# A change to a kernel

A Trainium2 kernel in raw Bass. Each change is traced through the code before it is run; then its result is given, and at the end why.

## The inputs

From the reference program:

~~~python
kernel_name = 'mk_adaln_d1_jaxref_r4_3edea1'
~~~

The reference program's inputs, by name, type and shape:

~~~text
L0_attn_x: float32 [8, 1024, 256]
L0_attn_Wq: float32 [256, 256]
L0_attn_bq: float32 [256]
L0_attn_Wk: float32 [256, 256]
L0_attn_bk: float32 [256]
L0_attn_Wv: float32 [256, 256]
L0_attn_bv: float32 [256]
L0_attn_Wp: float32 [256, 256]
L0_attn_bp: float32 [256]
L0_ffn_wqkv: float32 [2, 256, 1536]
L0_ffn_q_scale: float32 [2, 64]
L0_ffn_k_scale: float32 [2, 64]
L0_ffn_wo: float32 [2, 512, 256]
L0_ffn_ln_g: float32 [2, 256]
L0_ffn_ln_b: float32 [2, 256]
L0_ffn_w1: float32 [2, 256, 1364]
L0_ffn_b1: float32 [2, 1364]
L0_ffn_w2: float32 [2, 682, 256]
L0_ffn_b2: float32 [2, 256]
L0_c: float32 [8, 256]
L0_wmod: float32 [256, 1536]
~~~

## The kernel

This version passes the check below. Parts that the changes do not touch are left out, as marked.

~~~python
from contextlib import ExitStack
import numpy as np
import concourse.bass as bass
from concourse import mybir
F32 = mybir.dt.float32
F32R = mybir.dt.float32r
BF16 = mybir.dt.bfloat16
I32 = mybir.dt.int32
ALU = mybir.AluOpType
ACT = mybir.ActivationFunctionType
AX = mybir.AxisListType
P = 128
B, T, C = 8, 1024, 256
TB = T // P
CK = C // P
# ... lines 16 to 49 left out
    def __init__(self, nc, ctx):
        self.nc, self.ctx, self.all, self.signals = nc, ctx, [], []
# ... lines 52 to 54 left out
def prime(nc, signals):
    with nc.Block() as block:
        @block.sync
        def _(sp):
            for s in signals[0::NENG]:
                sp.sem_inc(s.sem, s.at(0, 0))
        @block.gpsimd
        def _(pool):
            for s in signals[1::NENG]:
                pool.sem_inc(s.sem, s.at(0, 0))
        @block.scalar
        def _(act):
            for s in signals[2::NENG]:
                act.sem_inc(s.sem, s.at(0, 0))
        @block.tensor
        def _(pe):
            for s in signals[3::NENG]:
                pe.sem_inc(s.sem, s.at(0, 0))
        @block.vector
        def _(dve):
            for s in signals[4::NENG]:
                dve.sem_inc(s.sem, s.at(0, 0))
class Signal:
    def __init__(self, sems, nc, name, per, by=1):
        self.sem, self.per, self.by, self.seen = sems.enter_context(nc.semaphore(name)), per, by, 0
        sems.signals.append(self)
    def at(self, i, n):
        return i * (self.per * self.by) + ((self.per + n) * self.by + 1)
    def before(self, i, n):
        return self.at(i, n - self.per)
class Chain(Signal):
    def start(self, eng, i):
        self.eng, self.i, self.seen = eng, i, 0
# ... lines 88 to 99 left out
    chain.step(eng.scalar_tensor_tensor(out=tmp, in0=tmp, scalar=-0.5, in1=v, op0=ALU.mult, op1=ALU.mult))
    return eng.scalar_tensor_tensor(out=y, in0=tmp, scalar=1.5, in1=y, op0=ALU.add, op1=ALU.mult)
# ... lines 102 to 119 left out
        exp_done = sems.enter_context(nc.semaphore("m_exp_done"))
# ... lines 121 to 125 left out
        stored = sems.enter_context(nc.semaphore("m_stored"))
# ... lines 127 to 202 left out
MATRICES = (0, CK, 1, CK + 1)
# ... lines 204 to 223 left out
    closing = [x for g, n in later_groups for x in step_fills(g, n, 0, "closing")]
# ... lines 225 to 227 left out
ORDERS = fill_orders()
SLOT_OF = {what: n % NSLOT for n, (what, _) in enumerate(ORDERS["body"])}
# ... lines 230 to 232 left out
    for what, _ in sorted(ORDERS["body"], key=lambda x: groups_first(x[0]) if x[0][0] in "su" else (0, ())):
# ... lines 234 to 237 left out
COUNT_OF, FILLS_OF = fill_counts()
def fills_before():
    before = {}
    for mode, order in ORDERS.items():
        last = {} if mode == "lead" else {SLOT_OF[what]: (what, at - 1) for what, at in ORDERS["body"]}
        for what, at in order:
# ... lines 244 to 246 left out
FILL_BEFORE = fills_before()
# ... lines 248 to 251 left out
        sig = lambda name, per, by=1: Signal(sems, nc, name, per, by)
        plain = lambda name: sems.enter_context(nc.semaphore(name))
# ... lines 254 to 283 left out
        e_t = sb("a_e_t", [P, 2, 4, 512])
# ... lines 285 to 295 left out
        const_made = plain("a_const_made")
        hi_split = plain("a_w_hi_split")
        lo_split = plain("a_w_lo_split")
# ... lines 299 to 309 left out
        full = {key: sig(f"a_{key[0]}_full{key[1]}", n) for key, n in FILLS_OF.items()}
        read = {key: sig(f"a_{key[0]}_read{key[1]}", n) for key, n in FILLS_OF.items()}
# ... lines 312 to 330 left out
        gated = sig("a_gated", 4)
# ... lines 332 to 340 left out
        f_stored = sig("a_f_stored", 1, 16)
# ... lines 342 to 366 left out
        rows_of = lambda dram, i: dram[i].rearrange("(t p) c -> p t c", p=P)
# ... lines 368 to 646 left out
                def read_of(what, a):
                    _, _, back, k = slot_of(what)
                    pe.wait_ge(back.sem, back.at(a, k + 1))
# ... lines 650 to 740 left out
                def meet_values(g, n, a):
                    half, s = STEPS1[n]
                    lo = max(512 * half, P * s) - 512 * half
                    for pair in range(2):
                        read_of(("s", g, n, pair), a)
                    if g == 0 and s % 2 == 0 and s >= 4 * half:
                        read_of(("v", s // 2), a)
                    if s == 0:
                        pe.wait_ge(out_read.sem, out_read.at(a, 2 * g + half))
                    for h in range(4):
                        mm = pe.matmul(outp[32 * h:32 * h + VW, lo:512], v_t[:, s, 4 * g + h, :],
                                       e_t[:, (g * NSTEP + n) % 2, h, 0:512 - lo],
                                       start=(s == 0), stop=(s == 4 * half + 3))
                    mm.then_inc(values_met.sem, 1)
# ... lines 755 to 1009 left out
NWIN = T // WIN
PAIRS = H2 // 2
NPP = NWIN * PAIRS
INNER = H2 * D2
HID = C * 4 * 2 // 3
HK = -(-HID // P)
# ... lines 1016 to 1019 left out
UNIT = 2
UT = UNIT * WIN
NU = NWIN // UNIT
FIRST = -6
TURN_LAG = 3
MEET_LAG = TURN_LAG + 1
OUT_LAG = MEET_LAG + 1
E_RING = TURN_LAG + 1
# ... lines 1028 to 1031 left out
    return [(0, w), (1, w - 1)] if w % K_RING == 0 else [(0, w - 1), (1, w)]
# ... lines 1033 to 1040 stand in the diff
    freqs = np.arange(T, dtype=f)[:, None] * (f(1.0) / f(10000.0) ** (half / f(D2)))[None, :]
# ... lines 1042 to 1045 left out
    rows = np.stack([cos * scale, sin * scale, cos / scale, sin / scale]).astype(f)
# ... lines 1047 to 1071 stand in the diff
        if pp % PAIRS == PAIRS - 1 and 0 <= (pp + 1) // PAIRS < NWIN:
            slots["t"].append(("kT", (pp + 1) // PAIRS))
# ... lines 1074 to 1078 left out
        for piece, u, m in sorted(MLP_AT.get(pp, ()), key=lambda x: x[0] == "hT"):
# ... lines 1080 to 1084 left out
        if 0 <= pp - MEET_LAG < NPP and (pp - MEET_LAG) % PAIRS == 0:
            slots["ot"].append(("oT", (pp - MEET_LAG) // PAIRS))
        if 0 <= pp - OUT_LAG < NPP and (pp - OUT_LAG) % PAIRS == PAIRS - 1:
# ... lines 1088 to 1093 stand in the diff
                final):
    with ExitStack() as ctx:
        sb = lambda name, shape, dt=F32: ctx.enter_context(nc.sbuf_tensor(f"{pre}_{name}", shape, dt))
        ps = lambda name, shape, dt=F32: ctx.enter_context(nc.psum_tensor(f"{pre}_{name}", shape, dt))
        sig = lambda name, per, by=1: Signal(sems, nc, f"{pre}_{name}", per, by)
        plain = lambda name: sems.enter_context(nc.semaphore(f"{pre}_{name}"))
        part = lambda name, shape: [sb(f"{name}_{x}", shape, F32R) for x in ("hi", "lo")]
        wqkv_p = part("wqkv", [P, CK, 3 * INNER])
        wo_p = part("wo", [P, PAIRS, C])
# ... lines 1103 to 1113 left out
        fl = sb("fl", [P, TB, C])
        fr = sb("fr", [P, TB, C])
        x1_l = sb("x1_l", [P, UNIT, C]) if final else None
        hs = sb("hs", [P, TB, P])
# ... lines 1118 to 1132 left out
        total = sb("total", [P, NPP, 2])
        share = sb("share", [P, NPP, 2])
        e = sb("e", [P, E_RING, 2, 2 * WIN])
        e_t = sb("e_t", [P, 2, 4, WIN])
        o_p = part("o", [P, PAIRS, WIN])
# ... lines 1138 to 1144 left out
        h_t = part("h_t", [P, CK, UT])
# ... lines 1146 to 1150 left out
        full = {n: sig(f"full_{n}", sum(1 for f in fills if f[0] != "oT")) for n, fills in FILLS.items()}
        read = {n: sig(f"read_{n}", len(fills)) for n, fills in FILLS.items()}
        const_made = plain("const_made")
        stage_zero = plain("stage_zero")
        raw_loaded = [plain(f"raw_loaded{n}") for n in range(7)]
        hi_split = plain("hi_split")
        lo_split = plain("lo_split")
# ... lines 1158 to 1163 stand in the diff
        f_hi = sig("f_hi", 4)
# ... lines 1165 to 1172 left out
        rotated = sig("rotated", NWIN)
        exp_done = sig("exp_done", NPP)
        q_hi = sig("q_hi", NWIN)
        k_hi = sig("k_hi", NWIN)
        share_done = sig("share_done", NPP)
        e_done = sig("e_done", NPP)
        pairs_met = sig("pairs_met", NPP)
        o_hi = sig("o_hi", NWIN)
        shifted = sig("shifted", 2 * NWIN - 1, 16)
        normed = sig("normed", NU)
        h_ready = sig("h_ready", 2 * NU)
        h_hi = sig("h_hi", NU)
        h_lo = sig("h_lo", NU)
        gelu_done = sig("gelu_done", HK * NU)
        multiplied = sig("multiplied", 2 * NU)
        hid_hi = sig("hid_hi", 2 * NU)
        hid_lo = sig("hid_lo", 2 * NU)
        b2_added = sig("b2_added", NU)
        gated = sig("gated", NU)
        finished = sig("finished", NU)
        f_stored = [sig(f"f_stored{u}", 1, 16) for u in range(NU)]
# ... lines 1194 to 1197 left out
        def loop(eng, body):
            if turns == 1:
                body(0)
            else:
                with eng.Fori(0, turns) as i:
                    body(i)
# ... lines 1204 to 1209 stand in the diff
        w1_raw = [x[:, 0:2 * HPAD].rearrange("p (a n) -> p a n", a=2) for x in (fr_flat, ag_flat)]
# ... lines 1211 to 1214 left out
        pieces = [(wqkv_raw[n], wqkv_p[0][:, n, :], wqkv_p[1][:, n, :]) for n in range(CK)]
        pieces += [(w1_raw[n], w1_p[0][:, n, :, :], w1_p[1][:, n, :, :]) for n in range(CK)]
        pieces += [(w2_tail, w2_p[0][:, HK - 1, :], w2_p[1][:, HK - 1, :]),
                   (wo_raw, wo_p[0][:, :, :], wo_p[1][:, :, :]),
                   (w2_raw, w2_p[0][:, 0:HK - 1, :], w2_p[1][:, 0:HK - 1, :])]
        W1_PIECE, TAIL_PIECE = CK, 2 * CK
# ... lines 1221 to 1227 stand in the diff
                sp.dma_start(wqkv_raw[n], wqkv[n * P:(n + 1) * P, :]).then_inc(raw_loaded[n], 16)
            for u in range(NU // 2):
                sp.dma_start(fl[:, blocks_of(u), :], rows_of(f_in, 0, u)).then_inc(f_loaded[u // 2].sem, 16)
# ... lines 1231 to 1237 left out
            sp.dma_start(w2_tail[0:HLAST, :], w2[(HK - 1) * P:HID, :]).then_inc(raw_loaded[TAIL_PIECE], 16)
            sp.dma_start(wo_raw, wo.rearrange("(k p) c -> p k c", p=P)).then_inc(raw_loaded[TAIL_PIECE + 1], 16)
            sp.dma_start(w2_raw, w2[0:(HK - 1) * P, :].rearrange("(k p) c -> p k c", p=P))\
              .then_inc(raw_loaded[TAIL_PIECE + 2], 16)
# ... lines 1242 to 1249 stand in the diff
                for a in range(2):
                    sp.dma_start(b1_c[:, a, 0:HK - 1], b1[a * HID:a * HID + (HK - 1) * P]
                                 .rearrange("(m p) -> p m", p=P)).then_inc(small_loaded, 16)
                    sp.dma_start(b1_c[0:HLAST, a, HK - 1:HK], b1[a * HID + (HK - 1) * P:(a + 1) * HID]
                                 .rearrange("(p m) -> p m", m=1)).then_inc(small_loaded, 16)
# ... lines 1255 to 1297 stand in the diff
                pool.memset(raw[:, :, HID:HPAD], 0.0).then_inc(stage_zero, 1)
            pool.memset(fr[:, TB - UNIT:TB, :], 0.0).then_inc(stage_zero, 1)
            pool.memset(hs[:, :, :], 0.0).then_inc(stage_zero, 1)
# ... lines 1301 to 1308 left out
            pool.affine_select(out=ident[:, :], in_=ident[:, :], compare_op=ALU.not_equal, fill=1.0, base=0,
                               pattern=[[-1, P]], channel_multiplier=1).then_inc(const_made, 1)
            m = mask[:, :, :].rearrange("p a (b n) -> p (a b) n", b=2)
            pool.affine_select(out=m[:, 0:4:3, :], in_=m[:, 0:4:3, :], compare_op=ALU.is_ge, fill=MASKED,
                               base=0, pattern=[[0, 2], [1, WIN]], channel_multiplier=-1).then_inc(const_made, 1)
# ... lines 1314 to 1319 stand in the diff
# ... lines 1320 to 1327 left out
            def body(i, closing=False):
# ... lines 1329 to 1333 left out
                def scale_k(w):
                    pool.wait_ge(summed_parts.sem, summed_parts.at(i, 2 * w + 2))
                    pool.wait_ge(inv_done.sem, inv_done.at(i, w + 1))
# ... lines 1337 to 1345 stand in the diff
                def piece_of_mlp(piece, u, m):
# ... lines 1347 to 1354 left out
# ... lines 1355 to 1361 stand in the diff
                        name, n, _ = FILL_AT[(piece, u, m)]
# ... lines 1363 to 1375 stand in the diff
                        if 0 <= pp - 1 < NPP:
# ... lines 1377 to 1383 left out
        def _(act):
# ... lines 1385 to 1387 left out
            act.wait_ge(const_made, n_const - 1)
# ... lines 1389 to 1397 stand in the diff
                    if what == "v":
                        if w >= 3:
                            act.wait_ge(pairs_met.sem, pairs_met.at(i, PAIRS * (w - 1)))
# ... lines 1401 to 1423 left out
                def exponentials(pp):
# ... lines 1425 to 1431 left out
                    ins.then_inc(exp_done.sem, 1)
                def inverse_root(done, k, seeded, out, src, log):
# ... lines 1434 to 1444 stand in the diff
                    if piece == "moments":
                        inverse_root(var_done, u + 2, rstd_seeded, rstd[:, :], var[:, :], var_log[:, :])
                    elif piece == "hT":
                        act.wait_ge(h_ready.sem, h_ready.at(i, 2 * (u + 2)))
                        act.activation(h_t[0][:, :, :], h_scaled[:, :, :], ACT.Copy).then_inc(h_hi.sem, 1)
# ... lines 1450 to 1456 stand in the diff
                        if m == HK - 1:
                            act.preload_act_table_set("natural_log_exp_and_others")
# ... lines 1459 to 1467 stand in the diff
                            for c in range(CK):
                                src, _ = wait_full(("fT", half, c))
                                act.activation(turned[0][:, c, 1 + 512 * half:513 + 512 * half], src[:, :], ACT.Copy)\
                                    .then_inc(f_hi.sem, 1)
# ... lines 1472 to 1477 stand in the diff
# ... lines 1478 to 1499 left out
                    for x in pieces_at(pp, closing):
                        if x[0] != "moments":
# ... lines 1502 to 1512 stand in the diff
                eng.activation(dst, src, ACT.Copy).then_inc(read[name].sem, 1)
            loop(act, body)
        @block.tensor
        def _(pe):
            pe.wait_ge(const_made, n_const - 1)
            def body(i, closing=False):
                def fill(what):
# ... lines 1520 to 1528 stand in the diff
                    return mm
                def turn_f(half):
                    pe.wait_ge(f_loaded[half].sem, f_loaded[half].at(i, 2))
# ... lines 1532 to 1560 left out
                def scores(pp):
# ... lines 1562 to 1566 left out
                    for j, (a, b) in enumerate(((0, 0), (1, 0), (0, 1))):
                        for hh, (slot, done) in enumerate(to):
                            rows = slice(D2 * hh, D2 * (hh + 1))
                            mm = pe.matmul(slot[:, lo:2 * WIN], q_p[a][rows, w % 2, p, :],
                                           k_p[b][rows, p, key_slots(w), :],
# ... lines 1572 to 1579 stand in the diff
                            at = (2 * hh + b) * WIN
# ... lines 1581 to 1592 stand in the diff
                            mm = pe.matmul(bank["ot"][D2 * hh:D2 * (hh + 1), p * WIN:(p + 1) * WIN],
# ... lines 1594 to 1601 stand in the diff
                                   p == 0, p == PAIRS - 1)
                    mm.then_inc(done, 1)
                def piece_of_mlp(piece, u, m):
                    if piece == "hT":
                        pe.wait_ge(normed.sem, normed.at(i, u + 2))
                        slot, done = fill((piece, u, m))
                        for c in range(CK):
                            for t in range(UNIT):
                                at = c * UT + t * P
# ... lines 1611 to 1618 stand in the diff
# ... lines 1619 to 1622 left out
                    elif piece == "w2":
                        slot, done = fill((piece, u, m))
# ... lines 1625 to 1640 stand in the diff
# ... lines 1641 to 1651 left out
                        if pp % PAIRS == 3 and 0 <= (pp + 1) // PAIRS < NWIN:
# ... lines 1653 to 1658 stand in the diff
        @block.vector
        def _(dve):
            for n, (raw, hi, lo) in enumerate(pieces):
                dve.wait_ge(hi_split, n + 1)
                dve.tensor_tensor(lo, raw, hi.bitcast(F32), ALU.subtract).then_inc(lo_split, 1)
            dve.wait_ge(const_made, n_const - 1)
# ... lines 1665 to 1673 stand in the diff
# ... lines 1674 to 1701 left out
                        dve.wait_ge(full["et"].sem, full["et"].at(i, k + 1))
# ... lines 1703 to 1719 left out
                def key_lo(w):
                    src, back = wait_full(("kT", w))
                    dve.wait_ge(k_hi.sem, k_hi.at(i, w + 1))
# ... lines 1723 to 1730 stand in the diff
                    if pp >= 2:
                        dve.wait_ge(pairs_met.sem, pairs_met.at(i, pp - 1))
                    lo = 1 if pp < PAIRS else 0
                    dve.tensor_copy(e_t[:, pp % 2, :, :].rearrange("p (h b) t -> p h b t", h=2)[:, :, lo:, :],
                                    src[:, :].rearrange("p (h b t) -> p h b t", h=2, b=2)[:, :, lo:, :])\
                        .then_inc(back, 1)
                def split_f(half):
                    for c in range(CK):
                        dve.wait_ge(f_hi.sem, f_hi.at(i, CK * half + c + 1))
                        name, _, _ = FILL_AT[("fT", half, c)]
# ... lines 1741 to 1762 stand in the diff
# ... lines 1763 to 1777 left out
                def piece_of_mlp(piece, u, m):
# ... lines 1779 to 1782 left out
                    elif piece == "hT":
                        src, back = wait_full((piece, u, m))
# ... lines 1785 to 1788 left out
# ... lines 1789 to 1797 stand in the diff
                            name, n, _ = FILL_AT[(piece, u, m)]
                            dve.wait_ge(read[name].sem, read[name].at(i, n + 1))
                            dve.sem_inc(multiplied.sem, 1)
                    elif piece == "w2":
                        src, back = wait_full((piece, u, m))
# ... lines 1803 to 1809 left out
                def late_pieces(pp):
# ... lines 1811 to 1817 stand in the diff
                        if pp == FIRST:
# ... lines 1819 to 1824 stand in the diff
                            shares(pp - 1)
                        if pp == 0:
                            dve.memset(var_tmp[:, 0:1], 0.0)
                        if 0 <= pp < NPP:
# ... lines 1829 to 1836 stand in the diff
# ... lines 1837 to 1842 left out
                    if not closing:
# ... lines 1844 to 1849 left out
                        if 0 <= pp - OUT_LAG < NPP and (pp - OUT_LAG) % PAIRS == PAIRS - 1:
# ... lines 1851 to 1858 stand in the diff
_INS = (["L0_attn_x", "L0_c", "L0_wmod"] + ["L0_attn_W" + n for n in "qkvp"] + ["L0_attn_b" + n for n in "qkvp"]
        + ["L0_ffn_" + n for n in ("wqkv", "q_scale", "k_scale", "wo", "ln_g", "ln_b", "w1", "b1", "w2", "b2")])
DEPTH = 2
def stage(nc, program, *args):
    with ExitStack() as ctx:
        sems = Semaphores(nc, ctx)
        program(nc, sems, *args)
        clear(nc, sems.all)
def build(nc, ins, tables, out, turns=B):
# ... lines 1868 to 1879 left out
        final = layer == DEPTH - 1
# ... lines 1881 to 1897 left out
~~~

## The check

Each version is built for the chip and then run in the instruction-level simulator with its race detector on. The run must end, and the outputs must be finite and agree with the reference within bounds. A version can fail by a data race, a semaphore race, a deadlock, NaN or inf, wrong values, a read of memory that it has not written, or a refusal by the build. The simulator fills memory that was never written with NaN and refuses most reads of bytes that still belong to an earlier tile. The race detector takes semaphore waits and drains, with what follows from them, as order. Queue order serves between TensorE's matmuls and transposes, except in the row-tile case below; on another engine it does not order a compute instruction's write after an earlier compute instruction's read, whatever the distance. It also counts as data races, when nothing orders them, two engines on one PSUM bank and 32-partition quadrant, reads included; two matmuls from different row tiles of one tiling mode into one bank and quadrant; and two Pool instructions in which different Q7 cores both read or both write the same 16 partitions, the cores being counted from each operand's start partition. A wait on an engine's compute instruction covers its earlier compute instructions. Most reads of SBUF or PSUM bytes last written under another tensor's name are refused, padding included.

## Change 1, to the kernel above

~~~diff
--- before.py
+++ after.py
@@ -1033,8 +1033,10 @@
 def key_slots(w):
     slots = [u % K_RING for _, u in key_blocks(w)]
     return slice(slots[0], slots[-1] + 1, max(slots[-1] - slots[0], 1))
-STEPS = NPP + OUT_LAG
-F_LATER = FIRST + 3
+SPAN = NPP - FIRST
+F_LATER = 2
+def carried(pp):
+    return pp + SPAN if pp + SPAN < NPP + OUT_LAG else None
 def rotary_tables():
     f = np.float32
     half = np.arange(0, D2, 2, dtype=f)
@@ -1047,25 +1049,34 @@
     return np.ascontiguousarray(rows.reshape(4, NWIN, P, D2).transpose(0, 2, 1, 3)).reshape(4, T, D2)
 def plan_mlp():
     plan = {}
-    put = lambda step, *piece: plan.setdefault(step, []).append(piece)
-    for u, s in ((-1, FIRST), (0, 13), (1, 21), (2, 29)):
+    put = lambda step, piece, u, m: plan.setdefault(step if step < NPP else step - SPAN, [])\
+        .append((piece, u if step < NPP else u - NU, m))
+    for u, s in ((-1, 1), (0, 13), (1, 21), (2, 29)):
         put(s, "moments", u, None)
         put(s + 1, "norm", u, None)
         put(s + 2, "hT", u, None)
         for m in range(HK):
             put(s + 3, "ag", u, m)
         put(s + 4, "product", u, None)
-        put(s + 5 + int(u < 0), "w2", u, None)
-    assert max(plan) < STEPS and sum(len(x) for x in plan.values()) == NU * (5 + HK)
+        put(s + 5, "w2", u, None)
+    assert max(plan) < NPP and sum(len(x) for x in plan.values()) == NU * (5 + HK)
     return plan
 MLP_AT = plan_mlp()
 def plan_fills():
     slots = {name: [] for name in ("p", "t", "s0", "s1", "et", "ot", "m0", "m1")}
     n_m = 0
-    for pp in range(FIRST, STEPS):
+    for pp in range(FIRST, NPP):
         if pp in (FIRST, F_LATER):
-            slots["et"].append(("fT", int(pp == F_LATER), 0))
-            slots["ot"].append(("fT", int(pp == F_LATER), 1))
+            for c, name in enumerate(("et", "ot") if pp == F_LATER else ("s0", "s1")):
+                slots[name].append(("fT", int(pp == F_LATER), c))
+        late = carried(pp)
+        if late is not None:
+            if late - TURN_LAG < NPP:
+                slots["et"].append(("et", late - TURN_LAG))
+            if late - MEET_LAG < NPP and (late - MEET_LAG) % PAIRS == 0:
+                slots["ot"].append(("oT", (late - MEET_LAG) // PAIRS))
+            if (late - OUT_LAG) % PAIRS == PAIRS - 1:
+                slots["t"].append(("wo", (late - OUT_LAG) // PAIRS))
         for what, step in (("q", -6), ("k", -5), ("v", 0)):
             if (pp - step) % PAIRS == 0 and 0 <= (pp - step) // PAIRS < NWIN:
                 slots["p"].append((what, (pp - step) // PAIRS))
@@ -1088,6 +1099,7 @@
             slots["t"].append(("wo", (pp - OUT_LAG) // PAIRS))
     return slots
 FILLS = plan_fills()
+LATE_FILLS = {("et", pp) for pp in range(NPP - TURN_LAG, NPP)} | {("oT", NWIN - 1), ("wo", NWIN - 2), ("wo", NWIN - 1)}
 FILL_AT = {f: (name, n, sum(1 for x in fills[:n] if x[0] != "oT"))
            for name, fills in FILLS.items() for n, f in enumerate(fills)}
 def layer_stage(nc, sems, pre, f_in, f_out, tables, wqkv, qs, ks, wo, lg, lb, w1, b1, w2, b2, mod_dram, x1_dram, turns,
@@ -1158,6 +1170,7 @@
         small_loaded = plain("small_loaded")
         tab_loaded = plain("tab_loaded")
         tab_made = plain("tab_made")
+        stores_met = plain("stores_met")
         f_loaded = [sig(f"f_loaded{half}", 2, 16) for half in range(2)]
         gate_loaded = sig("gate_loaded", 1, 16)
         x1_loaded = sig("x1_loaded", NU, 16)
@@ -1204,6 +1217,10 @@
             body(turns, closing=True)
         def pieces_at(pp, closing):
             return [x for x in MLP_AT.get(pp, ()) if x[1] < 0 or not closing]
+        def item_at(signal, i, n, ago):
+            return signal.at(i, n - ago * signal.per)
+        def fill_at(signal, i, n, what, ago):
+            return item_at(signal, i, n + 1, ago - int(what in LATE_FILLS))
         sample_before = lambda i, closing: turns - 1 if closing or turns == 1 else (i + (turns - 1)) % turns
         blocks_of = lambda u: slice(UNIT * (u % NU), UNIT * (u % NU) + UNIT)
         rows_of = lambda dram, i, u: dram[i, UT * (u % NU):UT * (u % NU + 1), :].rearrange("(t p) c -> p t c", p=P)
@@ -1221,7 +1238,7 @@
         n_loads = [2 if W1_PIECE <= n < TAIL_PIECE else 1 for n in range(len(pieces))]
         NSMALL = 2 + 4 + 1
         NTAB = 4 + 2
-        n_const = 8 + int(final)
+        n_const = 16 + int(final)
         @block.sync
         def _(sp):
             for n in range(CK):
@@ -1242,8 +1259,10 @@
             for n in range(4):
                 sp.dma_start(tab[:, n // 2, n % 2, :, :], tables[n].rearrange("(p w) d -> p w d", p=P))\
                   .then_inc(tab_loaded, 16)
-            for u in range(NU // 2, NU):
+            for u in range(NU // 2, NU - 1):
                 sp.dma_start(fl[:, blocks_of(u), :], rows_of(f_in, 0, u)).then_inc(f_loaded[u // 2].sem, 16)
+            if final:
+                sp.dma_start(x1_l[:, :, :], rows_of(x1_dram, turns - 1, -2)).then_inc(x1_loaded.sem, 16)
             with nc.allow_non_contiguous_dma(reason="vectors that go one value to a partition"):
                 sp.dma_start(ln_g[:, :], lg.rearrange("(k p) -> p k", p=P)).then_inc(small_loaded, 16)
                 sp.dma_start(ln_b[:, :], lb.rearrange("(k p) -> p k", p=P)).then_inc(small_loaded, 16)
@@ -1255,43 +1274,48 @@
             sp.dma_start(b2_r[:, 0, :], b2.partition_broadcast(P)).then_inc(small_loaded, 16)
             def body(i, closing=False):
                 before = sample_before(i, closing)
-                if final:
-                    sp.wait_ge(finished.sem, finished.before(i, NU))
-                    sp.dma_start(x1_l[:, :, :], rows_of(x1_dram, before, -1)).then_inc(x1_loaded.sem, 16)
-                for pp in range(FIRST, STEPS):
-                    if not closing and 0 <= pp - OUT_LAG < NPP and (pp - OUT_LAG) % PAIRS == PAIRS - 1:
+                def shift(w, ago):
+                    _, n, _ = FILL_AT[("wo", w)]
+                    sp.wait_ge(read["t"].sem, fill_at(read["t"], i, n, ("wo", w), ago))
+                    sp.dma_start(hs[1:P, w, :], fr[0:P - 1, w, P:C]).then_inc(shifted.sem, 16)
+                    if w + 1 < NWIN:
+                        sp.dma_start(hs[0:1, w + 1, :], fr[P - 1:P, w, P:C]).then_inc(shifted.sem, 16)
+                def load_unit(u, sample):
+                    sp.dma_start(fl[:, blocks_of(u), :], rows_of(f_in, sample, u)).then_inc(f_loaded[u // 2].sem, 16)
+                for pp in range(FIRST, NPP):
+                    late = carried(pp)
+                    if late is not None and (late - OUT_LAG) % PAIRS == PAIRS - 1:
+                        shift((late - OUT_LAG) // PAIRS, 1)
+                        if late == NPP + OUT_LAG - 1 and not closing:
+                            load_unit(NU - 1, i)
+                    if not closing and 0 <= pp - OUT_LAG and (pp - OUT_LAG) % PAIRS == PAIRS - 1:
                         w = (pp - OUT_LAG) // PAIRS
-                        _, n, _ = FILL_AT[("wo", w)]
-                        sp.wait_ge(read["t"].sem, read["t"].at(i, n + 1))
-                        sp.dma_start(hs[1:P, w, :], fr[0:P - 1, w, P:C]).then_inc(shifted.sem, 16)
-                        if w + 1 < NWIN:
-                            sp.dma_start(hs[0:1, w + 1, :], fr[P - 1:P, w, P:C]).then_inc(shifted.sem, 16)
+                        shift(w, 0)
                         if w % UNIT == UNIT - 1:
-                            u = w // UNIT
-                            nxt = 0 if turns == 1 else (i + 1) % turns
-                            sp.dma_start(fl[:, blocks_of(u), :], rows_of(f_in, nxt, u))\
-                              .then_inc(f_loaded[u // 2].sem, 16)
+                            load_unit(w // UNIT, 0 if turns == 1 else (i + 1) % turns)
                     for piece, u, m in pieces_at(pp, closing):
                         if piece != "w2":
                             continue
                         name, n, _ = FILL_AT[(piece, u, m)]
                         if final:
-                            sp.wait_ge(finished.sem, finished.at(i, u + 2))
+                            sp.wait_ge(finished.sem, finished.at(i, u + 3))
                         else:
                             sp.wait_ge(read[name].sem, read[name].at(i, n + 1))
+                            sp.sem_inc(stores_met, 1)
                         sp.dma_start(rows_of(f_out, before if u < 0 else i, u), fr[:, blocks_of(u), :])\
                           .then_inc(f_stored[u % NU].sem, 16)
-                        if final and not closing:
+                        if final and u == -2:
+                            sp.dma_start(x1_l[:, :, :], rows_of(x1_dram, before, -1)).then_inc(x1_loaded.sem, 16)
+                        elif final and not closing:
                             if u == -1:
                                 sp.dma_start(gate_r[:, 0, :], mod_dram[i, NMOD - 1, :].partition_broadcast(P))\
                                   .then_inc(gate_loaded.sem, 16)
-                            if u + 1 < NU - 1:
-                                sp.dma_start(x1_l[:, :, :], rows_of(x1_dram, i, u + 1)).then_inc(x1_loaded.sem, 16)
+                            sp.dma_start(x1_l[:, :, :], rows_of(x1_dram, i, u + 1)).then_inc(x1_loaded.sem, 16)
             loop(sp, body)
             for u in range(NU):
-                sp.wait_ge(f_stored[u].sem, f_stored[u].at(turns, int(u == NU - 1)))
+                sp.wait_ge(f_stored[u].sem, f_stored[u].at(turns, int(u >= NU - 2)))
             for half in range(2):
-                sp.wait_ge(f_loaded[half].sem, f_loaded[half].at(turns, 2))
+                sp.wait_ge(f_loaded[half].sem, f_loaded[half].at(turns, 2 - half))
         @block.gpsimd
         def _(pool):
             for raw in w1_raw:
@@ -1314,6 +1338,12 @@
             pool.affine_select(out=m[:, 1:3, :], in_=m[:, 1:3, :], compare_op=ALU.is_ge,
                                fill=MASKED, base=0, pattern=[[0, 2], [-1, WIN]], channel_multiplier=1)\
                 .then_inc(const_made, 1)
+            pool.memset(e[:, E_RING - 1, :, :], 0.0).then_inc(const_made, 1)
+            pool.memset(total[:, :, :], 1.0).then_inc(const_made, 1)
+            pool.memset(e_t[:, :, :, :], 0.0).then_inc(const_made, 1)
+            pool.memset(fl[:, TB - UNIT:TB, :], 0.0).then_inc(const_made, 1)
+            for x in o_p + h_t:
+                pool.memset(x[:, :, :].bitcast(F32), 0.0).then_inc(const_made, 1)
             pool.wait_ge(tab_loaded, 16 * NTAB)
             for a in range(2):
                 scales = qk_scale[:, a, :].rearrange("p (r d) -> p r d", r=2)
@@ -1337,9 +1367,9 @@
                     pool.tensor_tensor(qk_rot[:, 1, :, :], qk_rot[:, 1, :, :],
                                        inv[:, w, H2:2 * H2].unsqueeze(2).broadcast_to([P, H2, D2]), ALU.mult)\
                         .then_inc(rotated.sem, 1)
-                def share_out(pp):
+                def share_out(pp, ago=0):
                     lo = WIN if pp < PAIRS else 0
-                    pool.wait_ge(share_done.sem, share_done.at(i, pp + 1))
+                    pool.wait_ge(share_done.sem, item_at(share_done, i, pp + 1, ago))
                     weights = e[:, pp % E_RING, :, lo:]
                     pool.tensor_tensor(weights, weights, share[:, pp, :].unsqueeze(2)
                                        .broadcast_to([P, 2, 2 * WIN - lo]), ALU.mult).then_inc(e_done.sem, 1)
@@ -1355,7 +1385,7 @@
                     elif piece == "product":
                         for half in range(2):
                             ms = slice(HK // 2 * half, HK // 2 * (half + 1))
-                            pool.wait_ge(hid_hi.sem, hid_hi.at(i, 2 * (u + 1) + half + 1))
+                            pool.wait_ge(hid_hi.sem, hid_hi.at(i, 2 * (u + 2) + half + 1))
                             pool.tensor_tensor(hid_p[1][:, ms, :], ag[:, ms, 0, :], hid_p[0][:, ms, :].bitcast(F32),
                                                ALU.subtract).then_inc(hid_lo.sem, 1)
                     elif piece == "w2" and final:
@@ -1363,13 +1393,15 @@
                         pool.wait_ge(read[name].sem, read[name].at(i, n + 1))
                         if u >= 0:
                             pool.wait_ge(gate_loaded.sem, gate_loaded.at(i, 1))
-                        pool.wait_ge(x1_loaded.sem, x1_loaded.at(i, u + 2))
+                        pool.wait_ge(x1_loaded.sem, x1_loaded.at(i, u + 3))
                         rows = fr[:, blocks_of(u), :]
                         pool.tensor_tensor(rows, rows, gate_r[:, :, :].broadcast_to([P, UNIT, C]), ALU.mult)\
                             .then_inc(gated.sem, 1)
-                        pool.wait_ge(gated.sem, gated.at(i, u + 2))
+                        pool.wait_ge(gated.sem, gated.at(i, u + 3))
                         pool.tensor_tensor(rows, rows, x1_l[:, :, :], ALU.add).then_inc(finished.sem, 1)
-                for pp in range(FIRST, STEPS):
+                for pp in range(FIRST, NPP):
+                    if carried(pp) == NPP:
+                        share_out(NPP - 1, ago=1)
                     if not closing:
                         if pp % PAIRS == 1 and (pp + 3) // PAIRS < NWIN:
                             rotate((pp + 3) // PAIRS)
@@ -1389,9 +1421,9 @@
             act.preload_act_table_set("natural_log_exp_and_others")
             def body(i, closing=False):
                 act_steps.start(act, i)
-                def wait_full(what):
+                def wait_full(what, ago=0):
                     name, n, k = FILL_AT[what]
-                    act.wait_ge(full[name].sem, full[name].at(i, k + 1))
+                    act.wait_ge(full[name].sem, fill_at(full[name], i, k, what, ago))
                     return bank[name], read[name].sem
                 def take_projected(what, w):
                     src, back = wait_full((what, w))
@@ -1434,11 +1466,10 @@
                     act.wait_ge(done.sem, done.at(i, k))
                     act_steps.step(act.activation(log, src, ACT.Ln))
                     act.activation(out, log, ACT.Exp, scale=-0.5).then_inc(seeded.sem, 1)
-                def values_hi(w):
-                    act.wait_ge(pairs_met.sem, pairs_met.at(i, PAIRS * (w + 1)))
+                def values_hi(w, ago=0):
+                    act.wait_ge(pairs_met.sem, item_at(pairs_met, i, PAIRS * (w + 1), ago))
                     if w:
-                        _, _, k = FILL_AT[("wo", w - 1)]
-                        act.wait_ge(full["t"].sem, full["t"].at(i, k + 1))
+                        wait_full(("wo", w - 1), ago)
                     act.activation(o_p[0][:, :, :].rearrange("p a t -> p (a t)"), bank["ot"][:, :], ACT.Copy)\
                         .then_inc(o_hi.sem, 1)
                 def piece_of_mlp(piece, u, m):
@@ -1450,7 +1481,7 @@
                     elif piece == "ag":
                         if m == 0:
                             act.preload_act_table(ACT.Gelu)
-                            act.wait_ge(multiplied.sem, multiplied.at(i, 2 * (u + 1)))
+                            act.wait_ge(multiplied.sem, multiplied.at(i, 2 * (u + 2)))
                         src, _ = wait_full((piece, u, m))
                         act.activation(ag[:, m, 1, :], src[:, UT:2 * UT], ACT.Gelu, bias=b1_c[:, 1, m:m + 1])\
                             .then_inc(gelu_done.sem, 1)
@@ -1459,9 +1490,10 @@
                     elif piece == "product":
                         for half in range(2):
                             ms = slice(HK // 2 * half, HK // 2 * (half + 1))
-                            act.wait_ge(multiplied.sem, multiplied.at(i, 2 * (u + 1) + half + 1))
+                            act.wait_ge(multiplied.sem, multiplied.at(i, 2 * (u + 2) + half + 1))
                             act.activation(hid_p[0][:, ms, :], ag[:, ms, 0, :], ACT.Copy).then_inc(hid_hi.sem, 1)
-                for pp in range(FIRST, STEPS):
+                for pp in range(FIRST, NPP):
+                    late = carried(pp)
                     if not closing:
                         if pp in (FIRST, F_LATER):
                             half = int(pp == F_LATER)
@@ -1472,6 +1504,12 @@
                         if pp == FIRST:
                             act.wait_ge(lo_split, len(pieces))
                             act.wait_ge(small_loaded, 16 * NSMALL)
+                    if late is not None:
+                        if late - TURN_LAG < NPP:
+                            take_turned(act, i, late - TURN_LAG, ago=1)
+                        if (late - MEET_LAG) % PAIRS == PAIRS - 1:
+                            values_hi((late - MEET_LAG) // PAIRS, ago=1)
+                    if not closing:
                         if pp % PAIRS == 2 and (pp + 6) // PAIRS < NWIN:
                             take_projected("q", (pp + 6) // PAIRS)
                         if pp % PAIRS == 3 and (pp + 5) // PAIRS < NWIN:
@@ -1502,11 +1540,11 @@
                             piece_of_mlp(*x)
                 if not closing:
                     act_steps.end()
-            def take_turned(eng, i, pp):
+            def take_turned(eng, i, pp, ago=0):
                 name, n, k = FILL_AT[("et", pp)]
-                eng.wait_ge(full[name].sem, full[name].at(i, k + 1))
+                eng.wait_ge(full[name].sem, fill_at(full[name], i, k, ("et", pp), ago))
                 if pp >= 2:
-                    eng.wait_ge(pairs_met.sem, pairs_met.at(i, pp - 1))
+                    eng.wait_ge(pairs_met.sem, item_at(pairs_met, i, pp - 1, ago))
                 lo = 1 if pp < PAIRS else 0
                 dst = e_t[:, pp % 2, :, :].rearrange("p (h b) t -> p h b t", h=2)[:, :, lo:, :]
                 src = bank[name][:, :].rearrange("p (h b t) -> p h b t", h=2, b=2)[:, :, lo:, :]
@@ -1520,9 +1558,9 @@
                     name, n, _ = FILL_AT[what]
                     pe.wait_ge(read[name].sem, read[name].at(i, n))
                     return bank[name], full[name].sem
-                def read_of(what):
+                def read_of(what, ago=0):
                     name, n, _ = FILL_AT[what]
-                    pe.wait_ge(read[name].sem, read[name].at(i, n + 1))
+                    pe.wait_ge(read[name].sem, fill_at(read[name], i, n, what, ago))
                 def three(out, lhs, rhs, first, last):
                     for j, (a, b) in enumerate(((0, 0), (0, 1), (1, 0))):
                         mm = pe.matmul(out, lhs(a), rhs(b), start=(first and j == 0), stop=(last and j == 2))
@@ -1572,8 +1610,8 @@
                                            start=(j == 0), stop=(j == 2))
                             if j == 2:
                                 mm.then_inc(done, 1)
-                def turn_weights(pp):
-                    pe.wait_ge(e_done.sem, e_done.at(i, pp + 1))
+                def turn_weights(pp, ago=0):
+                    pe.wait_ge(e_done.sem, item_at(e_done, i, pp + 1, ago))
                     slot, done = fill(("et", pp))
                     for hh in range(2):
                         for b in range(1 if pp < PAIRS else 0, 2):
@@ -1581,12 +1619,12 @@
                             mm = pe.transpose(slot[:, at:at + WIN], e[:, pp % E_RING, hh, b * WIN:(b + 1) * WIN],
                                               ident[:, :])
                     mm.then_inc(done, 1)
-                def meet_values(pp):
+                def meet_values(pp, ago=0):
                     w, p = pp // PAIRS, pp % PAIRS
-                    read_of(("et", pp))
+                    read_of(("et", pp), ago)
                     if p == 0:
                         slot, _ = fill(("oT", w))
-                        read_of(("v", w))
+                        read_of(("v", w), ago)
                     first = 1 if w == 0 else 0
                     for hh in range(2):
                         for b, u in key_blocks(w):
@@ -1594,8 +1632,8 @@
                                            v[:, u % 3, 2 * p + hh, :], e_t[:, pp % 2, 2 * hh + b, :],
                                            start=(b == first), stop=(b == 1))
                     mm.then_inc(pairs_met.sem, 1)
-                def project_out(w):
-                    read_of(("oT", w))
+                def project_out(w, ago=0):
+                    read_of(("oT", w), ago)
                     slot, done = fill(("wo", w))
                     for p in range(PAIRS):
                         mm = three(slot[:, 0:C], lambda a: o_p[a][:, p, :], lambda b: wo_p[b][:, p, :],
@@ -1611,8 +1649,6 @@
                                 mm = pe.transpose(slot[:, at:at + P], hn[:, t, c * P:(c + 1) * P], ident[:, :])
                         mm.then_inc(done, 1)
                     elif piece == "ag":
-                        if u < 0 and m == 0:
-                            pe.wait_ge(lo_split, len(pieces))
                         pe.wait_ge(h_lo.sem, h_lo.at(i, u + 2))
                         slot, done = fill((piece, u, m))
                         for a in range(2):
@@ -1625,16 +1661,25 @@
                         for t in range(UNIT):
                             for m in range(HK):
                                 if t == 0 and m % (HK // 2) == 0:
-                                    pe.wait_ge(hid_lo.sem, hid_lo.at(i, 2 * (u + 1) + m // (HK // 2) + 1))
+                                    pe.wait_ge(hid_lo.sem, hid_lo.at(i, 2 * (u + 2) + m // (HK // 2) + 1))
                                 mm = three(slot[:, t * C:(t + 1) * C], lambda a: hid_p[a][:, m, t * P:(t + 1) * P],
                                            lambda b: w2_p[b][:, m, :], m == 0, m == HK - 1)
                         mm.then_inc(done, 1)
-                for pp in range(FIRST, STEPS):
+                for pp in range(FIRST, NPP):
+                    late = carried(pp)
                     if not closing:
                         if pp in (FIRST, F_LATER):
                             turn_f(int(pp == F_LATER))
                         if pp == FIRST:
                             pe.wait_ge(lo_split, CK)
+                    if late is not None:
+                        if late - TURN_LAG < NPP:
+                            turn_weights(late - TURN_LAG, ago=1)
+                        if late - MEET_LAG < NPP:
+                            meet_values(late - MEET_LAG, ago=1)
+                        if late == NPP + OUT_LAG - 1:
+                            project_out(NWIN - 1, ago=1)
+                    if not closing:
                         if pp % PAIRS == 2 and (pp + 6) // PAIRS < NWIN:
                             project("q", (pp + 6) // PAIRS)
                         if pp % PAIRS == 3 and (pp + 5) // PAIRS < NWIN:
@@ -1653,6 +1698,9 @@
                             turn_qk("kT", (pp + 1) // PAIRS)
                         if 0 <= pp - OUT_LAG < NPP and (pp - OUT_LAG) % PAIRS == PAIRS - 1:
                             project_out((pp - OUT_LAG) // PAIRS)
+                    if late == NPP:
+                        pe.wait_ge(lo_split, len(pieces))
+                        project_out(NWIN - 2, ago=1)
                     for x in sorted(pieces_at(pp, closing), key=lambda x: x[0] == "hT"):
                         piece_of_mlp(*x)
             loop(pe, body)
@@ -1665,9 +1713,9 @@
             def body(i, closing=False):
                 dve_steps.start(dve, i)
                 step = dve_steps.step
-                def wait_full(what):
+                def wait_full(what, ago=0):
                     name, n, k = FILL_AT[what]
-                    dve.wait_ge(full[name].sem, full[name].at(i, k + 1))
+                    dve.wait_ge(full[name].sem, fill_at(full[name], i, k, what, ago))
                     return bank[name], read[name].sem
                 def sum_squares(w):
                     dve.wait_ge(squared.sem, squared.at(i, w + 1))
@@ -1723,8 +1771,8 @@
                     hi, lo = (x[:, :, w % K_RING, :] for x in k_p)
                     dve.tensor_tensor(lo, src[:, :].rearrange("p (a t) -> p a t", a=PAIRS), hi.bitcast(F32),
                                       ALU.subtract).then_inc(back, 1)
-                def shares(pp):
-                    dve.wait_ge(exp_done.sem, exp_done.at(i, pp + 1))
+                def shares(pp, ago=0):
+                    dve.wait_ge(exp_done.sem, item_at(exp_done, i, pp + 1, ago))
                     dve.reciprocal(share[:, pp, :], total[:, pp, :]).then_inc(share_done.sem, 1)
                 def take_turned(pp):
                     src, back = wait_full(("et", pp))
@@ -1741,22 +1789,22 @@
                         cols = slice(1 + 512 * half, 513 + 512 * half)
                         dve.tensor_tensor(turned[1][:, c, cols], bank[name][:, :], turned[0][:, c, cols].bitcast(F32),
                                           ALU.subtract).then_inc(read[name].sem, 1)
-                def values_lo(w):
-                    dve.wait_ge(o_hi.sem, o_hi.at(i, w + 1))
+                def values_lo(w, ago=0):
+                    dve.wait_ge(o_hi.sem, item_at(o_hi, i, w + 1, ago))
                     dve.tensor_tensor(o_p[1][:, :, :].rearrange("p a t -> p (a t)"), bank["ot"][:, :],
                                       o_p[0][:, :, :].rearrange("p a t -> p (a t)").bitcast(F32), ALU.subtract)\
                         .then_inc(read["ot"].sem, 1)
-                def add_attention(w):
-                    src, back = wait_full(("wo", w))
+                def add_attention(w, ago=0):
+                    src, back = wait_full(("wo", w), ago)
                     stored = f_stored[w // UNIT]
-                    dve.wait_ge(stored.sem, stored.at(i, 1) if w // UNIT == NU - 1 else stored.at(i, 0))
+                    dve.wait_ge(stored.sem, stored.at(i, int(w // UNIT == NU - 2)))
                     dve.tensor_tensor(fr[:, w, :], src[:, 0:C], fl[:, w, :], ALU.add).then_inc(back, 1)
                 def moments(u):
                     w = UNIT * (u % NU)
-                    _, n, _ = FILL_AT[("wo", w + UNIT - 1)]
-                    count = lambda signal, n: signal.before(i, n) if u < 0 else signal.at(i, n)
-                    dve.wait_ge(read["t"].sem, count(read["t"], n + 1))
-                    dve.wait_ge(shifted.sem, count(shifted, min(2 * (w + UNIT), 2 * NWIN - 1)))
+                    last = ("wo", w + UNIT - 1)
+                    _, n, _ = FILL_AT[last]
+                    dve.wait_ge(read["t"].sem, fill_at(read["t"], i, n, last, int(u < 0)))
+                    dve.wait_ge(shifted.sem, item_at(shifted, i, min(2 * (w + UNIT), 2 * NWIN - 1), int(u < 0)))
                     for t in range(UNIT):
                         dve.bn_stats(stats[:, t, 0, :], fr[:, w + t, 0:P])
                         ins = dve.bn_stats(stats[:, t, 1, :], hs[:, w + t, :])
@@ -1789,9 +1837,9 @@
                         dve.sem_inc(back, 1)
                     elif piece == "ag":
                         if m == 0:
-                            dve.wait_ge(hid_lo.sem, hid_lo.at(i, 2 * (u + 1)))
+                            dve.wait_ge(hid_lo.sem, hid_lo.at(i, 2 * (u + 2)))
                         src, back = wait_full((piece, u, m))
-                        dve.wait_ge(gelu_done.sem, gelu_done.at(i, HK * (u + 1) + m + 1))
+                        dve.wait_ge(gelu_done.sem, gelu_done.at(i, HK * (u + 2) + m + 1))
                         dve.scalar_tensor_tensor(out=ag[:, m, 0, :], in0=src[:, 0:UT], scalar=b1_c[:, 0, m:m + 1],
                                                  in1=ag[:, m, 1, :], op0=ALU.add, op1=ALU.mult).then_inc(back, 1)
                         if m % (HK // 2) == HK // 2 - 1:
@@ -1811,7 +1859,10 @@
                     for x in pieces_at(pp, closing):
                         if x[0] in ("w2", "moments", "norm", "hT"):
                             piece_of_mlp(*x)
-                for pp in range(FIRST, STEPS):
+                for pp in range(FIRST, NPP):
+                    late = carried(pp)
+                    if late == NPP:
+                        shares(NPP - 1, ago=1)
                     if not closing:
                         if pp in (FIRST, F_LATER):
                             split_f(int(pp == F_LATER))
@@ -1819,6 +1870,12 @@
                             dve.wait_ge(const_made, n_const)
                             dve.wait_ge(tab_made, 4)
                             dve.wait_ge(small_loaded, 16 * NSMALL)
+                    if late is not None:
+                        if (late - MEET_LAG) % PAIRS == PAIRS - 1:
+                            values_lo((late - MEET_LAG) // PAIRS, ago=1)
+                        if (late - OUT_LAG) % PAIRS == PAIRS - 1:
+                            add_attention((late - OUT_LAG) // PAIRS, ago=1)
+                    if not closing:
                         if 0 <= pp < NPP:
                             scores_met(pp)
                         if 0 <= pp - 1 < NPP:
@@ -1829,8 +1886,6 @@
                             row_tops(pp)
                         if pp % PAIRS == 2 and 0 <= (pp + 2) // PAIRS < NWIN:
                             query_lo((pp + 2) // PAIRS)
-                    if pp < 0:
-                        late_pieces(pp)
                     if closing:
                         activated(pp, 0, 3)
                     else:
@@ -1851,8 +1906,7 @@
                             add_attention((pp - OUT_LAG) // PAIRS)
                         if pp % PAIRS == 1 and (pp + 3) // PAIRS < NWIN:
                             inverse_norms((pp + 3) // PAIRS)
-                    if pp >= 0:
-                        late_pieces(pp)
+                    late_pieces(pp)
                 if not closing:
                     dve_steps.end()
             loop(dve, body)
~~~

### Trace

**Step 1. The diff in order.**
- Constants: STEPS goes. SPAN = NPP-FIRST = 38 (NPP 32, FIRST -6), F_LATER = 2, and `carried(pp)` returns 32..36 for pp = -6..-2.
- `plan_mlp`: unit 2's ag, product and w2 wrap to steps -6, -5, -4 as u=-2. Unit -1 runs at steps 1..6.
- `plan_fills`: fT half 0 uses banks s0/s1 and half 1 uses et/ot. Carried et 29..31, oT 7, wo 6 and wo 7 come early. LATE_FILLS is added.
- New semaphore `stores_met`, helpers `item_at` and `fill_at`, and n_const 8 -> 16.
- sync: unit 3 of fl is loaded inside the body; x1_l, shift, store and final waits move.
- gpsimd: eight memsets (e slot 3, total, e_t, fl, o_p, h_t); `share_out(31, ago=1)`; MLP indices +1.
- scalar, tensor, vector: carried take_turned, values_hi, turn_weights, meet_values, project_out, shares, values_lo, add_attention; f_stored waits and MLP indices.

**Step 2. Fill lists.** The et list starts et29, et30, et31 (pp -6, -5, -4), then fT(1,0) at 2, then et0 at 3. ot starts oT7 at -6, fT(1,1) at 2, oT0 at 4. t starts wo6 at -6, wo7 at -2. TensorE issues them in that order; at -2 `project_out(NWIN - 1, ago=1)` precedes the q transpose. For a late fill `ago - int(what in LATE_FILLS)` is 0, so the wait is in this turn's numbering. For oT6, ago stays 1 and refers to last turn. These counts agree.

**Step 3. MLP counts.** Per turn, ag runs for u = -2, -1, 0, 1, so item u+2 is right for multiplied, gelu_done, hid_hi and hid_lo. moments, norm and hT run for -1..2, and `h_lo.at(i, u + 2)` gives at(i,0) for u=-2, meaning last turn's fourth. The shift is matched there.

**Step 4. DMA counts.** f_loaded[1] has per 2, by 16, primed to 33. The prologue adds 16 for unit 2 and the body at pp=-2 adds 16 for unit 3: 65 = at(0,2), met before turn_f(1) at pp=2. Its end wait at(turns,1) fits. x1_loaded: prologue 1, then one after each of u=-2..1; `at(i, u + 3)` fits. The fl unit 3 reload follows shift(7), which waits for add_attention(7). Ordered.

**Step 5. f_stored.** Unit 2's rows are rewritten at w=4,5 after this turn's u=-2 store, and at(i,1) covers that. Unit 3's rows are rewritten at -6 and -2 after last turn's store, covered by at(i,0). Both hold.

**Step 6. Do the item signals allow for carried items running first?** `prime` sets each semaphore to `s.at(0, 0)`, as if a full turn were already done. For share_done, per = 32, so the primed value is 33. In turn 0 VectorE first executes `shares(NPP-1, ago=1)` under `if late == NPP`. That ends in `.then_inc(share_done.sem, 1)`, so the value becomes 34 = at(0,1). The body then runs shares(0)..shares(30), because `shares(pp - 1)` stops at pp=31. The true count after shares(pp) is therefore at(i, pp+2).

Pool waits `item_at(share_done, i, pp + 1, ago)`. For share_out(0) this is at(0,1) = 34, which the increment of shares(31) already met. shares(0) brings 35. Nothing in that wait orders `dve.reciprocal(share[:, 0, :], ...)` before Pool's read of `share[:, 0, :]`.

For share_out(31, ago=1) the target is at(i, 32-32) = at(i,0). In turn 0 that is the primed 33, so Pool can read share[:,31,:] before shares(31) writes it. In turn 1 it is 65, reached by shares(30) of turn 0 (33+1+31 = 65), again before shares(31).

**Step 7. Could another wait close it?** Before share_out(31), Pool waits only on tab_loaded, plus its own constants; no VectorE increment after shares(31) is named. share_out contains one wait, the printed one. rotate (left out) or scale_k may wait on VectorE, but they come after this first carried call, which is the first statement of the step. Pool and VectorE are independent queues; the Trainium skill's architecture overview says they synchronize only through semaphores. The race on share[:,31,:] stays open.

**Step 8. The same slip in e_done.** Pool's share_out(31) is the first e_done increment of a turn, reaching at(i,1). `turn_weights(31, ago=1)` waits for at(i,0), one item short. TensorE may transpose e slot 3 while Pool multiplies it in place. For in-body pp the wait is likewise one early.

**Step 9. pairs_met.** Four carried meets run first (28..31), so item n completes at at(i, n+4). values_hi(7, ago=1) waits at(i,0), already true after last turn's meet_values(27). Its added `wait_full(("wo", 6), ago)` covers TensorE only through pp=-6, so the meets of pp = -5, -4, -3 into bank ot are not ordered before ScalarE's read of ot. That is a bank conflict as well; the Trainium skill's PSUM page asks for a guard by bank and quadrant. take_turned is still safe: full of et pp comes after meet_values(pp-2) on TensorE, and TensorE completes in order.

**Step 10. o_hi.** values_hi(7) is its first increment in a turn. values_lo(7) waits `item_at(o_hi, i, 8, 1)` = at(i,0), met before that ScalarE write of o_p[0]. Another unordered pair.

**Step 11. Constants.** There are eight new increments and n_const = 16. TensorE waits only n_const-1. If Pool makes all of them in printed order, h_t[1]'s memset is the one not covered, and ag(-2) reads h_t[1] at pp=-6 behind a primed h_lo. The lines making the earlier constants are left out, so this one is only probable. total and e_t lie before the last increment and are covered.

**Step 12. First contents.** e slots 1, 2 and v are read at -6 of turn 0 with no printed write. They may be staging for wqkv_raw, whose binding is left out; `pe.wait_ge(lo_split, CK)` stands before the carried reads. Undecided. share[:,31,:] has no printed memset, so an early Pool read there would also meet unwritten bytes, depending on timing.

**Step 13. Weighing.** The item signals are off by their carried count: one for share_done, e_done and o_hi's window, four for pairs_met. The unordered pairs exist on every schedule and in every turn. The unwritten read of share arises only if Pool arrives first. There is no sign of a deadlock, since every wrong wait is too low. The forecast is a data race, first on share (VectorE reciprocal against Pool multiply) or on e and bank ot just after.

Verdict before the run: it fails with a data race (chance of passing: 4 in 100).

### Result

The version failed with a data race.

~~~text
RaceCondition: Single-core race (core 0)
READ(b0_share) without proper synchronization with prior op WRITE(b0_share) which is DVE instruction #1519, but this READ is only synchronized with DVE instructions through #1516.
Prior Instruction I-10401 : DVE Reciprocal wait:S[b0_exp_done]>=R[DVE_tmp_10398] out=[dt.float32@b0_share_set+62:[[64, 128], [1, 2]]] in=[dt.float32@b0_total_set+62:[[64, 128], [1, 2]]]  update:S[b0_share_done]++1
Current Instruction I-7150 :  PL TensorTensor wait:S[b0_share_done]>=R[Pool_tmp_7147] out=[dt.float32@b0_e_set+1536:[[2048, 128], [1, 512]]] in=[dt.float32@b0_e_set+1536:[[2048, 128], [1, 512]], dt.float32@b0_share_set+62:[[64, 128], [1, 2], [0, 256]]] op=AluOpType.mult  update:S[b0_e_done]++1
~~~

## Trying a fix

Step 6 found it: Pool's S[b0_share_done] wait lets b0_share_set+62 be read before DVE #1519. Steps 8 to 10 share the slip; `shifted` (three carried DMAs) and likely `b2_added` do too. Priming below `at(0, 0)` restores every count; for step 11's doubt TensorE is made to wait for the last constant.

~~~diff
--- before.py
+++ after.py
@@ -58,22 +58,23 @@
         def _(sp):
             for s in signals[0::NENG]:
-                sp.sem_inc(s.sem, s.at(0, 0))
+                sp.sem_inc(s.sem, s.at(0, -s.late))
         @block.gpsimd
         def _(pool):
             for s in signals[1::NENG]:
-                pool.sem_inc(s.sem, s.at(0, 0))
+                pool.sem_inc(s.sem, s.at(0, -s.late))
         @block.scalar
         def _(act):
             for s in signals[2::NENG]:
-                act.sem_inc(s.sem, s.at(0, 0))
+                act.sem_inc(s.sem, s.at(0, -s.late))
         @block.tensor
         def _(pe):
             for s in signals[3::NENG]:
-                pe.sem_inc(s.sem, s.at(0, 0))
+                pe.sem_inc(s.sem, s.at(0, -s.late))
         @block.vector
         def _(dve):
             for s in signals[4::NENG]:
-                dve.sem_inc(s.sem, s.at(0, 0))
+                dve.sem_inc(s.sem, s.at(0, -s.late))
 class Signal:
+    late = 0
     def __init__(self, sems, nc, name, per, by=1):
         self.sem, self.per, self.by, self.seen = sems.enter_context(nc.semaphore(name)), per, by, 0
@@ -1205,4 +1206,6 @@
         finished = sig("finished", NU)
         f_stored = [sig(f"f_stored{u}", 1, 16) for u in range(NU)]
+        for carried_sig, late in ((share_done, 1), (e_done, 1), (pairs_met, 4), (o_hi, 1), (shifted, 3), (b2_added, 1)):
+            carried_sig.late = late
         dve_steps = Chain(sems, nc, f"{pre}_dve_steps", 5 * NU + 4 * NWIN)
         act_steps = Chain(sems, nc, f"{pre}_act_steps", NU + NWIN)
@@ -1553,5 +1556,5 @@
         @block.tensor
         def _(pe):
-            pe.wait_ge(const_made, n_const - 1)
+            pe.wait_ge(const_made, n_const)
             def body(i, closing=False):
                 def fill(what):
~~~

After the carried items each count stands at `at(i, 0)`, so item n again ends at `at(i, n)`, and the carried waits need this turn's increments. Their producers stand ahead in queue order, so no deadlock shows. The risks are the first contents of `e` slots 1 and 2 and of `v`, the left-out use of `b2_added`, and any hazard that the first race hid. Together they leave the outcome near even. Chance of passing: 55 in 100.

The patched version deadlocked.

~~~text
DeadlockException: Deadlock detected!
simulate(): machine quiescent with 11 timeline(s) still parked — deadlock:
  Core 0: DVE waits for PL, PL waits for DVE.
  The program has branches, so an instruction said to be still to come may never run.
  Core 0: DVE is stuck at I-10494 (TensorTensor, kernel.py:1856): b0_b2_added (Sem251) is 4 and must be >= 5. PL I-7198 (TensorTensor, kernel.py:1386) would add 1, but comes 14 instructions after I-7170, where PL is stuck; 4 more instructions would add to it.
  Core 0: PL is stuck at I-7170 (TensorTensor, kernel.py:1370): b0_inv_done (Sem228) is 9 and must be >= 10. DVE I-10506 (TensorScalarPtr, kernel.py:102) would add 1, but comes 6 instructions after I-10494, where DVE is stuck; 7 more instructions would add to it.
[cut]
~~~

### A second try, on top of the first

The first fault no longer shows in the printed message, but the first patch fell short: its guess about `b2_added` was wrong. With per = 4, `late` = 1 primes it to 4. DVE I-10494 needs 5, which is `at(0, 0)` and the unlowered prime. The message names Pool I-7198 as the next producer, 14 instructions after I-7170; Pool is stuck there on b0_inv_done, whose producer, DVE I-10506, stands behind I-10494. So the additions likely follow an unwrapped piece with u = -1..2, as `h_lo` does. For u = -2 the needed one is last turn's fourth, `at(i, 0)`, and turn 0 must have it primed. No `b2_added` item is carried ahead of its count. The entry goes; share_done, e_done, pairs_met, o_hi and shifted keep theirs, since their carried increments are printed. The message is cut after both parked queues.

~~~diff
--- before.py
+++ after.py
@@ -1206,5 +1206,5 @@
         finished = sig("finished", NU)
         f_stored = [sig(f"f_stored{u}", 1, 16) for u in range(NU)]
-        for carried_sig, late in ((share_done, 1), (e_done, 1), (pairs_met, 4), (o_hi, 1), (shifted, 3), (b2_added, 1)):
+        for carried_sig, late in ((share_done, 1), (e_done, 1), (pairs_met, 4), (o_hi, 1), (shifted, 3)):
             carried_sig.late = late
         dve_steps = Chain(sems, nc, f"{pre}_dve_steps", 5 * NU + 4 * NWIN)
~~~

The prime of `b2_added` is 5 again, so DVE passes I-10494, reaches I-10506 and raises b0_inv_done to the 10 that Pool needs. The other five primes match increments printed in the carried block. Left are hazards the run stopped short of: later turns, the closing part, the final layer, and the fr rows of unit 2 in turn 0. A pass is somewhat more likely than not. Chance of passing: 62 in 100.

The patched version passed the check.

The run confirms the five lowered primes together, in the simulator; the patched version was not run on a chip. It cures the fault and gives up no part of the change. The run does not show that TensorE's wait for `n_const` is needed. The first try guessed at left-out lines for `b2_added`: "restores every count" and "no deadlock shows" were false, since that signal deadlocked. The second try's account of the additions is likewise inferred.

## Why change 1 failed

The code gives the rule: where carried items run first and waits keep the old item numbers, the value before the loop (the prime and what the prologue adds) must lack their increments. Before the change `share_out(31)` waited `at(i, 32)` in its own turn, after `shares(31)`. A signal with no carried item must keep its full prime: with a lowered one its waits ask for a later item, which may never come, as with `b2_added`. A chip would be exposed too: the architecture page says engines synchronize only through semaphores (not run).

The trace in hindsight. Step 6 decided it, with 33, 34 and 65 all recounting correctly. Two later steps are false in a detail. Step 9 counts the meet of pp=-5 among the unordered ones, but ScalarE's carried `take_turned` of pair 31 waits for the et fill that TensorE issues after `meet_values(29)`; that meet is ordered, and the meet of pp=-3 is enough for the fault. Step 12 puts the read of e slot 2 at -6, but `turn_weights(30, ago=1)` reads it at -5; only slot 1 and v are read at -6.

Steps 8 to 10 name further cases of the same fault, and the patched version lowers their primes by 1, 4 and 1. The list in step 13 omits `shifted`. Three carried DMAs (two for w=6, one for w=7) leave `moments(-1)` waiting on `at(i, 0)`, which is 241 in turn 0 and already primed. The patched version primes 193.

Steps 7, 11 and 12 rest partly on left-out lines. The patched version makes TensorE wait for all constants, so no run shown settles the doubt of step 11. It orders Pool's read of `share[:,31,:]` after `shares(31)`. It leaves the first contents of `e` slots 1 and 2 and of `v`, doubted in step 12, as they were and passes, so they do not fail the simulator there; that settles nothing for a chip.

To carry over. When a software-pipelined loop moves trailing items of one turn to the start of the next, recount every semaphore those items increment. Either the waits are renumbered to the new order, as `LATE_FILLS` does for `full` and `read`, or the value before the loop (the prime and what the prologue adds) must fall short by exactly the carried increments; otherwise each wait on that signal is met that many items early. Lowering the prime of a signal that carries nothing can deadlock instead.
